# A change to a kernel

A Trainium2 kernel in raw Bass. Each change is traced through the code before it is run; then its result is given, and at the end why.

## The inputs

From the reference program:

~~~python
kernel_name = 'mk_decoder_postln_d1_seqx_r4_97d4a1'
~~~

The reference program's inputs, by name, type and shape:

~~~text
x: float32 [32, 128, 1024]
ctx_4096: float32 [32, 128, 1024]
L0_attn_wq: float32 [1024, 1024]
L0_attn_wk: float32 [256, 1024]
L0_attn_wv: float32 [256, 1024]
L0_attn_wo: float32 [1024, 1024]
L0_xattn_weight: float32 [128, 128, 3]
L0_ffn_A: float32 [8, 16, 1024]
L0_ffn_B: float32 [8, 1024, 16]
L0_ffn_Wr: float32 [8, 1024]
L0_ffn_br: float32 [8]
~~~

## The kernel

This version passes the check below. Parts that the changes do not touch are left out, as marked.

~~~python
from contextlib import ExitStack
import numpy as np
import concourse.bass as bass
from concourse import mybir
F32 = mybir.dt.float32
F32R = mybir.dt.float32r
ALU = mybir.AluOpType
ACT = mybir.ActivationFunctionType
AX = mybir.AxisListType
B, S, D = 32, 128, 1024
P = 128
KT = D // P
HEADS, KVH, DH = 32, 8, 32
NU = 2
NI = KVH // NU
NJ = HEADS // KVH
NC = NU * NJ
HALF = DH // 2
BANK = 512
KV = KVH * DH
NG = 3
SLOTS = NG * KT
# ... lines 23 to 26 left out
LN_EPS = 1e-5
COS_EPS = 1e-8
MASKED = 1e30
TAPS = 3
# ... lines 31 to 39 left out
def after(t, per, k):
    return t * per + k
def arrivals(t, par):
    return (t - par) * (16 // 2) + 16
def wait(eng, sem, count):
    if isinstance(count, int) and count <= 0:
        return
    eng.wait_ge(sem, count)
def valid(t):
    return not isinstance(t, int) or 0 <= t < B
def at_step(t, n):
    return isinstance(t, int) and t == n
def steps(eng, step, first, last, lead, tail):
    lo, hi = first + lead, last - tail + 1
    assert lo % 2 == 0 and hi % 2 == 0
    for t in range(first, lo):
        step(t, t % 2)
    with eng.Fori(lo // 2, hi // 2) as i:
        step(i * 2, 0)
        step(i * 2 + 1, 1)
    for t in range(hi, last + 1):
        step(t, t % 2)
def later_weights(weights):
    lo = weights[:, NG * KT * BANK:2 * NG * KT * BANK]
    both = weights[:].rearrange("p (l m) -> p l m", l=2)
    rest = KT * D + D
    return (both[:, :, 0:KT * D].rearrange("p l (t n) -> p l t n", t=KT),
            both[:, :, KT * D:rest],
            lo[:, rest:rest + 2 * TAPS * P].rearrange("p (l n) -> p l n", l=2))
def build(nc, xT, x, ctx_in, wqkv, wo, wx, wa, wb, br, rope, mask, ident, out):
    ot_dram = nc.dram_tensor("ot_scratch", [B, P, D], F32, kind="Internal").ap()
    cs_dram = nc.dram_tensor("cs_scratch", [B, 2, D], F32, kind="Internal").ap()
    sim_dram = nc.dram_tensor("sim_scratch", [B, len(SIM_TABLE), D + SIM_PAD], F32, kind="Internal").ap()
    with ExitStack() as both:
        weights = both.enter_context(nc.sbuf_tensor("weights", [P, 2 * NG * KT * BANK], F32R))
        raw = both.enter_context(nc.sbuf_tensor("raw", [P, 2, D], F32))
        halves = both.enter_context(nc.sbuf_tensor("halves", [P, 2, 2, KT, S], F32R))
        wo_ps = [both.enter_context(nc.psum_tensor(f"wo_ps{n}", [P, BANK], F32)) for n in range(2)]
        xn0 = both.enter_context(nc.sbuf_tensor("xn0", [P, D], F32))
        kept = both.enter_context(nc.sbuf_tensor("kept", [P, D // 4 + BANK], F32))
        att = both.enter_context(nc.sbuf_tensor("att", [P, TAPS, D], F32))
        handoff = (
            xn0, [both.enter_context(nc.semaphore(f"xn_in{n}")) for n in range(2)],
            [both.enter_context(nc.semaphore(f"o_in{n}")) for n in range(2)],
            both.enter_context(nc.semaphore("o_hi")),
            both.enter_context(nc.semaphore("o_lo")),
            both.enter_context(nc.semaphore("wo_done")),
            [both.enter_context(nc.semaphore(f"ot_out{n}")) for n in range(NU)],
            both.enter_context(nc.semaphore("ot_read")),
            both.enter_context(nc.semaphore("sim_made")),
            both.enter_context(nc.semaphore("sim_out")),
            both.enter_context(nc.semaphore("added0")),
            both.enter_context(nc.semaphore("counted0")),
            both.enter_context(nc.sbuf_tensor("y0", [P, D], F32)),
# ... lines 94 to 100 stand in the diff
        with ExitStack() as ctx:
            part2(nc, ctx, weights, raw, halves, wo_ps, handoff, x, wa, br, ident, ot_dram, sim_dram, out)
def part1(nc, ctx, weights, raw, halves, wo_ps, handoff, xT, ctx_in, wqkv, wo, wx, wb,
          rope, mask, ident, x, ot_dram, cs_dram, sim_dram):
    def sb(name, shape, dt=F32):
        return ctx.enter_context(nc.sbuf_tensor(name, shape, dt))
    def ps(name):
        return ctx.enter_context(nc.psum_tensor(name, [P, BANK], F32))
    def sem(name):
        return ctx.enter_context(nc.semaphore(name))
    w_sb = weights[:].rearrange("p (l g t n) -> p l g t n", l=2, g=NG, t=KT)
# ... lines 112 to 118 stand in the diff
    zero = sb("zero", [P, 1])
    rot1 = sb("rot1", [P, 2, BANK])
    rot2 = y0[:].rearrange("p (r n) -> p r n", r=2)
    qn = (xn0[:, BANK:D], xn0[:, 0:BANK])
    kx = [rot1[:, r, KV:BANK] for r in range(2)]
    v_new = sb("v_new", [P, 2, KV])
    v_t = sb("v_t", [P, 2, KV])
    qt = sb("qt", [P, NU, BANK])
    kt = sb("kt", [P, 2, KV])
# ... lines 128 to 133 left out
    blocks = sb("blocks", [P, NU, QB, NJ, NI, SB])
    pt = sb("pt", [P, NU, QB, NJ, NI, SB])
    ot = sb("ot", [P, NU, BANK])
    ctx_t = sb("ctx_t", [P, (CB + 1) * S])
    sq = xn1
# ... lines 139 to 143 left out
    pv_ps = ps("pv_ps")
# ... lines 145 to 148 left out
    set_up = sem("set_up")
# ... lines 150 to 153 left out
    qkv_done = sem("qkv_done")
# ... lines 155 to 167 left out
    p_in = [sem(f"p_in{u}") for u in range(NU)]
# ... lines 169 to 191 left out
    PIECES = NG * GP
    HD = D // 2
    block = ctx.enter_context(nc.Block())
# ... lines 195 to 198 left out
    def w_piece(n, part):
        return w_sb[:, part, n // GP, (n % GP) * WK:(n % GP + 1) * WK, :]
# ... lines 201 to 203 left out
    landing = [raw[:, 1], ctx_t[:, 0:D], raw[:, 0]]
# ... lines 205 to 207 left out
        src = landing[lands(n)]
        if n < KT:
            return [(src, wo_sb[:, 0, n], wo_sb[:, 1, n])]
        if n == KT + 1:
            return [(src, wb_sb[:, 0], wb_sb[:, 1])]
        return [(src[:, 0:TAPS * P], wx_sb[:, 0], wx_sb[:, 1])]
    def later_done(eng, n):
        by = n in BY_POOL
        wait(eng, later_lo[by], sum((m in BY_POOL) == by for m in range(n + 1)))
# ... lines 217 to 224 stand in the diff
            wait(sp, x_lo, after(t - 2, 2, 2))
            sp.dma_start(xraw[:, par], xT[t]).then_inc(x_in[par], 16)
        def load_ctx(t):
            wait(sp, sq_done, after(t - 1, 1, 1))
            wait(sp, nb_done, after(t - 1, 2, 2))
            first = ctx_in[t, 0, 0:1]
            sp.dma_start(ctx_t[:], bass.AP(tensor=first.tensor, offset=first.offset,
                                           ap=[[CB * S, P], [1, (CB + 1) * S]])).then_inc(c_in, 16)
        def move_v(t, par):
            wait(sp, pv_done, after(t - 2, NU, NU))
            wait(sp, rope_read, after(t, NG, 1))
            sp.dma_start(v_t[:, par], v_new[:, par]).then_inc(v_in, 16)
        def move_p(a, u):
            if at_step(a, 0):
                sp.wait_ge(set_up, 3)
            wait(sp, turned, after(a, NC, NJ * (u + 1)))
            if u == 1:
                wait(sp, pv_done, after(a - 1, NU, NU))
            for qb in range(QB):
                if at_step(a, B - 1) and u == 1 and qb == QB - 1:
                    continue
                for kb in range(qb + 1):
                    sp.dma_start(pt[kb * SB:(kb + 1) * SB, u, qb], blocks[qb * SB:(qb + 1) * SB, u, kb]
# ... lines 248 to 254 stand in the diff
        def load_later(n):
            if n == 0:
                wait(sp, x_lo, 2 * B)
            elif n == 1:
                wait(sp, sq_done, B)
                wait(sp, nb_done, 2 * B)
            elif n == 2:
                wait(sp, o_lo, 2)
            else:
# ... lines 264 to 271 left out
        def load_o(t):
            wait(sp, x_lo, 2 * (B - 1 + t))
            if t == 1:
                later_done(sp, KT - 2)
            for u in range(NU):
                wait(sp, ot_out[u], after(t, 16, 16))
            sp.dma_start(raw[:, t], ot_dram[t]).then_inc(o_in[t], 16)
        def load_third_o():
            later_done(sp, KT)
            for u in range(NU):
                wait(sp, ot_out[u], after(2, 16, 16))
            sp.dma_start(raw[:, 0], ot_dram[2]).then_inc(o_in[0], 16)
# ... lines 284 to 290 left out
        def store_zeros():
            sp.wait_ge(set_up, 1)
# ... lines 293 to 295 left out
        def store_sims():
# ... lines 297 to 300 left out
            sp.dma_start(sim_row(sim_dram, 2, 0), own).then_inc(own_out, 16)
# ... lines 302 to 313 left out
        def step(t, par):
# ... lines 315 to 319 left out
            if at_step(t, B - 2):
                load_o(0)
# ... lines 322 to 333 left out
            if at_step(t, LAST):
                store_sims()
                store_first_half(b)
                sp.wait_ge(own_out, 16)
                sp.wait_ge(sim_out, 16 * 6)
                start_att(sp, att, att_in, sim_dram, 0, 0)
            if at_step(t, B):
                load_later(7)
                load_later(8)
                load_o(1)
                wait(sp, q_turned, NU * B)
                sp.dma_start(xn0[:], x[0]).then_inc(xn_in[0], 16)
                sp.wait_ge(sq_done, B)
                sp.dma_start(xn1[:], x[1]).then_inc(xn_in[1], 16)
            if valid(a):
                wait(sp, pv_done, after(a - 1, NU, 1))
# ... lines 350 to 362 left out
            if at_step(t, B):
                load_later(9)
                load_third_o()
            if at_step(t, B - 2):
                load_later(0)
            if valid(b) and not at_step(t, LAST):
                store_first_half(b)
            if at_step(t, B):
                store_later_half(b)
# ... lines 372 to 378 stand in the diff
        def project(t, par, g, k):
            if g == 0 and k == 0:
                wait(pe, x_lo, after(t, 2, 2))
            if k == 0:
                wait(pe, rope_read, after(t, NG, g - 1))
            if isinstance(t, int) and t == 0 and k % WK == 0:
                pe.wait_ge(w_lo, g * GP + k // WK + 1)
            for n, (xl, wl) in enumerate(((0, 0), (0, 1), (1, 0))):
                mm = pe.matmul(qkv_ps[(par + g) % 2][:], xs[:, par, xl, k], w_sb[:, wl, g, k],
                               start=(k == 0 and n == 0), stop=(k == KT - 1 and n == 2))
            if k == KT - 1:
                mm.then_inc(qkv_done, 1)
        def turn_k(t, par):
            wait(pe, roped, after(t, NG, 1))
            wait(pe, qt_in, after(t - 1, NU, NU))
            for u in range(NU):
                mm = pe.transpose(turn_ps[:, u * P:(u + 1) * P], kx[par][:, u * P:(u + 1) * P], id_t[:])
            mm.then_inc(k_turned, 1)
        def turn_q(t, u):
            wait(pe, roped, after(t, NG, 2 + u))
            if u == 1:
                wait(pe, qt_in, after(t, NU, 1))
# ... lines 401 to 405 left out
        def score(a, par, u):
            wait(pe, qt_in, after(a, NU, u + 1))
# ... lines 408 to 416 left out
        def weigh(a, par, u):
# ... lines 418 to 420 left out
            wait(pe, ot_read, after(a, NU, u))
            for i in range(NI):
                g = NI * u + i
                mm = pe.matmul(pv_ps[32 * i:32 * i + 32, :].rearrange("d (j b q) -> d j b q", j=NJ, b=QB),
# ... lines 425 to 428 left out
        def project_out(t, n, k):
            if n == 0 and k == 0:
                wait(pe, o_lo, 2 * (t + 1))
            if t == 0 and n == 0:
                later_done(pe, k)
            if t == 0 and k == 0:
                wait(pe, rope_read, after(B - 1, NG, n + 2))
            if t == 1 and k == 0:
                wait(pe, added0, n + 1)
            for m, (ol, wl) in enumerate(((0, 0), (0, 1), (1, 0))):
                mm = pe.matmul(wo_ps[n][:], halves[:, t, ol, k], wo_sb[:, wl, k, n * BANK:(n + 1) * BANK],
                               start=(k == 0 and m == 0), stop=(k == KT - 1 and m == 2))
            if k == KT - 1:
                mm.then_inc(wo_done, 1)
        def step(t, par):
            a, b, c = t - 1, t - 2, t - 3
            if at_step(t, 0):
                pe.wait_ge(set_up, 2)
                for _ in range(WARM):
# ... lines 448 to 483 left out
    def _(dve):
        def rotate(t, par, g):
# ... lines 486 to 489 left out
            wait(dve, qkv_done, after(t, NG, g + 1))
            wait(dve, roped, after(t, NG, g - 1))
# ... lines 492 to 495 left out
            dve.tensor_tensor(o1, q3, cos, ALU.mult)
# ... lines 497 to 500 left out
            ins = dve.tensor_tensor(o2.rearrange("p h (z d) -> p h z d", z=2), swapped, sin, ALU.mult)
# ... lines 502 to 505 left out
        def mask_min(a, c):
            u, j = divmod(c, NJ)
            wait(dve, scored, after(a, NU, u + 1))
            wait(dve, expd, after(a, NC, c - 1))
            dve.sem_inc(held)
            for i in range(NI):
                ins = dve.tensor_tensor_reduce(sm[:, c % 2, i * P:(i + 1) * P], s_ps[i][:, j * P:(j + 1) * P],
                                               mask_t[:], 1.0, 3e38, ALU.add, ALU.min, smin[:, c % 2, i:i + 1])
# ... lines 514 to 525 left out
        def low_later(n):
            dve.wait_ge(later_hi, n + 1)
            for src, hi, lo in later_parts(n):
                ins = dve.tensor_tensor(lo, src, hi.bitcast(F32), ALU.subtract)
            ins.then_inc(later_lo[0], 1)
        def sum_neighbours(t):
            wait(dve, nb_done, after(t, 2, 2))
            wait(dve, cs_out, after(t, 16, 0))
            dve.tensor_reduce(csum[:, 1], nb[:].rearrange("p (j s) -> p j s", s=S), AX.X, ALU.add).then_inc(summed, 1)
        def neighbours_of_second():
            dve.wait_ge(c_in, 16 * 2)
            dve.wait_ge(summed, 1)
            dve.tensor_tensor(nb[:], ctx_t[:, 0:D], ctx_t[:, S:S + D], ALU.mult).then_inc(nb_done, 2)
        def add_first(half):
            cols = slice(half * BANK, (half + 1) * BANK)
            dve.wait_ge(wo_done, half + 1)
            dve.wait_ge(xn_in[0], 16)
            dve.wait_ge(roped, NG * B)
# ... lines 544 to 549 stand in the diff
        def cosines():
            dve.wait_ge(cos_step, 1)
            dve.tensor_tensor(right, norm[:, 0:QD], norm[:, 1:QD + 1], ALU.mult).then_inc(cos_step, 1)
            dve.tensor_tensor(own, norm[:, 0:QD], norm[:, 0:QD], ALU.mult).then_inc(cos_step, 1)
            dve.wait_ge(cos_step, 2)
            dve.tensor_tensor(right, right, nbs, ALU.mult).then_inc(sim_made, 1)
            dve.wait_ge(cos_step, 3)
            dve.tensor_tensor(own, own, sqs[:, 0:QD], ALU.mult).then_inc(sim_made, 1)
        for n in range(PIECES):
            dve.wait_ge(w_hi, n + 1)
            dve.tensor_tensor(w_piece(n, 1), stage(n), w_piece(n, 0).bitcast(F32), ALU.subtract).then_inc(w_lo, 1)
# ... lines 561 to 565 left out
        def step(t, par):
            a, b = t - 1, t - 2
            if at_step(t, 0):
                dve.wait_ge(x_hi, 2)
                dve.tensor_tensor(xs[:, 1, 1], xraw[:, 1], xs[:, 1, 0].bitcast(F32), ALU.subtract).then_inc(x_lo, 2)
# ... lines 571 to 595 left out
                    low_later((p - 4) // 3 * 2)
                if at_step(t, B) and p == 3:
                    dve.wait_ge(cs_in, 32)
                    dve.tensor_scalar(norm, sqs, COS_EPS * COS_EPS, None, ALU.max).then_inc(cs_bound, 1)
                if at_step(t, B) and p in (2, 4, 5):
                    low_later(p + 2)
                if at_step(t, B) and p == 7:
                    add_first(0)
            if at_step(t, LAST):
# ... lines 605 to 610 stand in the diff
        def high_x(t, par):
            wait(act, x_in[par], arrivals(t, par))
            wait(act, qkv_done, after(t - 2, NG, NG))
            nc.scalar.copy(xs[:, par, 0], xraw[:, par]).then_inc(x_hi, 1)
        def square(t):
            wait(act, c_in, after(t, 16, 16))
            wait(act, cs_out, after(t, 16, 0))
            for j in range(CB):
                cols = slice(j * S, (j + 1) * S)
                ins = nc.scalar.activation(sq[:, cols], ctx_t[:, cols], ACT.Square, accum_out=csum[:, 0, j:j + 1])
            ins.then_inc(sq_done, 1)
        def copy_q(t, u):
            wait(act, q_turned, after(t, NU, u + 1))
            wait(act, scored, after(t - 1, NU, u + 1))
            nc.scalar.copy(qt[:, u], turn_ps[:]).then_inc(qt_in, 1)
        def copy_k(t, par):
            wait(act, k_turned, after(t, 1, 1))
            wait(act, scored, after(t - 2, NU, NU))
            nc.scalar.copy(kt[:, par], turn_ps[:, 0:KV]).then_inc(kt_in, 1)
        def exponent(a, c):
            wait(act, masked, after(a, NC, c + 1))
            wait(act, scaled, after(a, NC, c - 1))
            wait(act, inverted, after(a, NC, c - 1))
            for i in range(NI):
                ins = nc.scalar.activation(pexp[:, c % 2, i * P:(i + 1) * P], sm[:, c % 2, i * P:(i + 1) * P],
                                           ACT.Exp, bias=smin[:, c % 2, i:i + 1], scale=-1.0,
                                           accum_out=psum_row[:, c % 2, i:i + 1])
# ... lines 638 to 646 stand in the diff
            act.wait_ge(pv_done, NU * (B - 1))
            for kb in range(QB):
                act.dma_start(pt[kb * SB:(kb + 1) * SB, 1, qb], blocks[qb * SB:(qb + 1) * SB, 1, kb]
                              ).then_inc(p_in[1], 16)
        def high_later(n):
            act.wait_ge(qkv_done, after(B - 1, NG, min(n // (KT // 2), 2) + 1))
            parts = later_parts(n)
            arrived = [m for m in range(n + 1) if lands(m) == lands(n)]
            act.wait_ge(later_in[lands(n)], 16 * sum(len(later_parts(m)) for m in arrived))
            for src, hi, _ in parts:
                ins = nc.scalar.copy(hi, src)
            ins.then_inc(later_hi, 1)
        high_x(0, 0)
# ... lines 660 to 670 stand in the diff
                act.dma_start(sim_row(sim_dram, n, 1), right).then_inc(sim_out, 16)
        def take_root():
            act.wait_ge(cs_in, 16 * 2)
# ... lines 674 to 682 stand in the diff
                copy_k(0, 0)
                high_x(1, 1)
                square(0)
                copy_q(0, 0)
                return
            if valid(t) and not at_step(t, 1):
                square(t)
            for p in range(NC):
                if p == 7 and at_step(t, LAST):
                    move_last_row()
                if p == 3 and valid(a):
                    copy_q(a, 1)
                if p == 2 and valid(t + 1):
                    high_x(t + 1, 1 - par)
                if p == 3 and valid(c) and not at_step(t, LAST):
                    read_ot(c, 1)
                if p == 5 and valid(b) and not at_step(t, LAST):
                    read_ot(b, 0)
                if p == 7 and at_step(t, LAST):
# ... lines 702 to 708 stand in the diff
                    copy_k(t, par)
                if p == 7 and valid(t):
                    copy_q(t, 0)
                if valid(a):
                    exponent(a, p)
                if at_step(t, 1) and p == 3:
                    square(1)
                if at_step(t, B - 1):
                    if p == 2:
                        high_out(0)
# ... lines 719 to 722 left out
                if at_step(t, B):
# ... lines 724 to 727 left out
                    if p == 6:
                        high_out(1)
# ... lines 730 to 733 left out
    def _(pool):
        def low_x(t, par, half):
            k = slice(half * KT // 2, (half + 1) * KT // 2)
            wait(pool, x_hi, after(t, 1, 1))
            pool.tensor_tensor(xs[:, par, 1, k], xraw[:, par, k], xs[:, par, 0, k].bitcast(F32),
                               ALU.subtract).then_inc(x_lo, 1)
        def neighbour(t, half):
            lo, hi = half * HD, (half + 1) * HD
            wait(pool, c_in, after(t, 16, 16))
            wait(pool, summed, after(t - 1, 1, 1))
            pool.tensor_tensor(nb[:, lo:hi], ctx_t[:, lo:hi], ctx_t[:, lo + S:hi + S], ALU.mult).then_inc(nb_done, 1)
        def add_k(t, par):
            r = par % 2
            wait(pool, rope_read, after(t, NG, 1))
            wait(pool, k_turned, after(t - 1, 1, 1))
            pool.tensor_tensor(kx[par], rot1[:, r, 0:KV], rot2[:, r, 0:KV], ALU.add).then_inc(roped, 1)
        def add_q(t, par, u):
            r = (par + 1 + u) % 2
            wait(pool, rope_read, after(t, NG, 2 + u))
            wait(pool, q_turned, after(t - 1, NU, u + 1))
            pool.tensor_tensor(qn[u][:], rot1[:, r], rot2[:, r], ALU.add).then_inc(roped, 1)
        def scale(a, c):
            wait(pool, inverted, after(a, NC, c + 1))
            wait(pool, turned, after(a, NC, c - 1))
# ... lines 758 to 765 stand in the diff
            pool.wait_ge(later_hi, n + 1)
            for src, hi, lo in later_parts(n):
                ins = pool.tensor_tensor(lo, src, hi.bitcast(F32), ALU.subtract)
            ins.then_inc(later_lo[1], 1)
        def low_out(t, half):
            cols = slice(half * HD, (half + 1) * HD)
            pool.wait_ge(o_hi, t + 1)
            hi, lo = (halves[:, t, part].rearrange("p t s -> p (t s)")[:, cols] for part in range(2))
            pool.tensor_tensor(lo, raw[:, t, cols], hi.bitcast(F32), ALU.subtract).then_inc(o_lo, 1)
        def step(t, par):
            a, b = t - 1, t - 2
            if at_step(t, 0):
                add_k(0, 0)
                pool.wait_ge(w_lo, PIECES - STAGES + STAGES // 2)
                pool.memset(pt[:], 0.0).then_inc(set_up, 1)
# ... lines 781 to 784 left out
            for p in range(NC):
# ... lines 786 to 800 left out
                    neighbour(t + 1, (p - 5) // 2)
                if at_step(t, B - 1):
                    if p in (3, 4):
                        low_out(0, p - 3)
                    if p in (6, 7):
                        low_later(1 + 2 * (p - 6))
                if at_step(t, B) and p in (3, 6):
                    low_later(p + 2)
                if at_step(t, B) and p == 7:
# ... lines 810 to 815 stand in the diff
    cols = slice(h * BANK, (h + 1) * BANK)
    for (first, last), row in zip(RUNS, (0, 2, 3)):
        sp.dma_start(att[first:last, :, cols],
                     sim_dram[t, row, cols].unsqueeze(0).unsqueeze(0).broadcast_to([last - first, TAPS, BANK])
                     ).then_inc(att_in[h], 16)
    rows = sim_dram[t, 0:TAPS, cols]
    both_edges = bass.AP(tensor=rows.tensor, offset=rows.offset, ap=[[2 * (D + SIM_PAD), 2]] + [list(d) for d in rows.ap])
    sp.dma_start(att[EDGES[0]:EDGES[1] + 1:EDGES[1] - EDGES[0], :, cols], both_edges).then_inc(att_in[h], 16)
def sim_row(sim_dram, n, shift):
# ... lines 825 to 827 left out
def part2(nc, ctx, weights, raw, halves, wo_ps, handoff, x, wa, br, ident, ot_dram, sim_dram, out):
    def sb(name, shape, dt=F32):
        return ctx.enter_context(nc.sbuf_tensor(name, shape, dt))
    def ps(name):
        return ctx.enter_context(nc.psum_tensor(name, [P, BANK], F32))
    def sem(name):
        return ctx.enter_context(nc.semaphore(name))
    wo_sb, wb_sb, wx_sb = later_weights(weights)
    wx_sb = wx_sb.rearrange("p l (k o) -> p l k o", k=TAPS)
# ... lines 837 to 843 stand in the diff
    y3 = sb("y3", [P, D])
    x1 = sb("x1", [P, 2, D + 2])
    prod = sb("prod", [P, PB, BANK])
    prods = sb("prods", [P, PB, 2, BANK], F32R)
    late = sb("late", [P, 2, 2, D])
    xt = sb("xt", [P, KT, S])
    wa_t = sb("wa_t", [P, KT * LOWW])
    br_t = sb("br_t", [P, H])
    id_t = sb("id2_t", [P, P])
    part_t = oraw[:, 1, BANK:BANK + P]
    logit = sb("logit", [P, H])
    nmax = sb("nmax", [P, 1])
    gate = sb("gate", [P, H])
    gsum = sb("gsum", [P, 1])
# ... lines 858 to 867 stand in the diff
    ffn_ps = [ps("ffn_ps0"), ps("ffn_ps1")]
    consts_in = sem("consts2_in")
# ... lines 870 to 878 stand in the diff
    prod_lo = sem("prod_lo")
    last_lo = sem("last_lo")
    part_made = sem("part_made")
    first_normed = sem("first_normed")
    late_normed = sem("late_normed")
    xt_late = sem("xt_late")
    scaled_out = sem("scaled_out")
    summed_out = sem("summed_out")
    conv_done = sem("conv_done")
    x2_turned = sem("x2_turned")
    xt_in = sem("xt_in")
    low_done = sem("low_done")
    low_step = sem("low_step")
    gate_in = sem("gate_in")
    gate_done = sem("gate_done")
    gated_done = sem("gated_done")
    low_turned = sem("low_turned")
    lt_hi = sem("lt_hi")
# ... lines 897 to 903 stand in the diff
    LEAD, TAIL = 6, 5
# ... lines 905 to 911 stand in the diff
        return wo_ps if at_step(t, B - 2) else conv_ps if at_step(t, B - 1) else ffn_ps
    def ffn_out(t):
        return ffn_ps if at_step(t, B - 2) else ffn_place(t)
    def third(t):
        return 0 if at_step(t, B - 2) else 1 if at_step(t, B - 1) else 2
    def third_added(t, half):
        return after(t - 2 if at_step(t, B - 1) else t, 2, half + 1)
    def third_y(t):
        return yz[1] if at_step(t, B - 1) else y3
    def conv_at(t):
        return FIRST_CONV_AT if at_step(t, 0) else CONV_AT
    def own_home(t, m):
        return at_step(t, B - 1) and m >= PB
    def lt_home(t, part):
        return os_t[:, 1, 1, part] if at_step(t, B - 1) else lt[:, part]
# ... lines 927 to 931 left out
    def prods_home(t, m, part):
        if own_home(t, m):
            both = os_t[:, (m - PB) // 2, (m - PB) % 2].rearrange("p t s -> p (t s)")
            return both[:, part * BANK:(part + 1) * BANK]
        return prods[:, m % PB, part]
    block = ctx.enter_context(nc.Block())
    @block.sync
    def _(sp):
        def load_o(t, par):
            wait(sp, o_lo, after(t - 2, 2, 2))
            sp.dma_start(oraw[:, par], ot_dram[t]).then_inc(o_in[par], 16)
        def load_xn(t, par):
            wait(sp, added[0], after(t - 2, 2, 2))
            sp.dma_start(xn[par][:], x[t]).then_inc(xn_in[par], 16)
        def load_att(t, h):
# ... lines 947 to 959 stand in the diff
                load_xn(t + 1, 1 - par)
            if valid(t) and not at_step(t, 0):
                load_att(t, 0)
            if at_step(t, 1):
                sp.dma_start(id_t[:], ident).then_inc(consts_in, 16)
                sp.dma_start(br_t[:], br).then_inc(consts_in, 16)
                sp.dma_start(wa_t[:], wa).then_inc(consts_in, 16)
            if valid(t - 3):
# ... lines 968 to 981 left out
    def _(pe):
        def project(t, par, n, k):
            if n == 0 and k == 0:
                wait(pe, o_lo, after(t, 2, 2))
# ... lines 986 to 990 left out
            if k == KT - 1:
                mm.then_inc(wo_done, 1)
# ... lines 993 to 1073 left out
        for _ in range(WARM):
# ... lines 1075 to 1081 left out
        reduce_rank(B - 2)
        carry_x2(B - 2, 0, 0)
        carry_x2(B - 2, 0, 1)
        turn_low(B - 2)
        turn_x2(B - 1, 1, 0)
        turn_x2(B - 1, 1, 1)
        reduce_rank(B - 1)
        expand(B - 2)
        turn_low(B - 1)
# ... lines 1091 to 1099 stand in the diff
                wait(dve, wo_done, after(t, 2, half + 1))
                if half == 0:
                    wait(dve, xn_in[par], arrivals(t, par))
                dst = yz[0][:, cols]
                ins = dve.tensor_tensor(dst, wo_ps[half][:], xn[par][:, cols], ALU.add)
            elif n == 1:
                wait(dve, conv_done, after(t, UNITS, TAPS * (half + 1)))
                wait(dve, normed[1], after(t - 1, 1, 1))
                dst = yz[1][:, cols]
                ins = dve.tensor_tensor(dst, conv_ps[half][:], x1[:, par, 1 + half * BANK:1 + (half + 1) * BANK], ALU.add)
            else:
# ... lines 1111 to 1116 left out
                ins = dve.scalar_tensor_tensor(dst, ffn_place(t)[half][:], FFN_SCALE, x2[:, par, cols], ALU.mult, ALU.add)
# ... lines 1118 to 1132 left out
        def average(t, n):
# ... lines 1134 to 1136 left out
            dve.bn_aggr(mv[own][:], stats[own][:]).then_inc(averaged[n], 1)
            dve.wait_ge(averaged[n], after(t, 1, 1))
            dve.tensor_scalar(nmean[own][:], mv[own][:, 0:1], -1.0, None, ALU.mult)
            dve.tensor_scalar(var[own][:], mv[own][:, 1:2], LN_EPS / FFN_SCALE ** 2 if n == 2 and at_step(t, B - 2) else LN_EPS,
                              None, ALU.add).then_inc(var_done[n], 1)
        def multiply(t, par, m):
            h, k = divmod(m, TAPS)
            if k == 0:
                wait(dve, att_in[h], after(t, 64, 64))
            if own_home(t, m):
                wait(dve, o_lo, 2 * ((m - PB) // 2 + B - 1))
# ... lines 1148 to 1153 left out
            dve.tensor_tensor(prod_home(t, m), att[:, k, h * BANK:(h + 1) * BANK],
                              x1[:, par, h * BANK + k:h * BANK + k + BANK], ALU.mult).then_inc(prod_done, 1)
        def rest_last(m):
            dve.wait_ge(prod_hi, after(B - 1, UNITS, m + 1))
            dve.tensor_tensor(prods_home(B - 1, m, 1), prod_home(B - 1, m), prods_home(B - 1, m, 0).bitcast(F32),
                              ALU.subtract).then_inc(last_lo, 1)
        def make_part():
            dve.wait_ge(consts_in, 48)
            dve.tensor_scalar(part_t[:], id_t[:], 1.0 / FFN_SCALE, None, ALU.mult).then_inc(part_made, 1)
        def normalise3_late(t, par):
            cols = slice(BANK, D)
            dve.wait_ge(shifted[2], t + 1)
            dve.wait_ge(stored[par], arrivals(t, par) - 16)
            dve.tensor_scalar(res[:, par, cols], third_y(t)[:, cols], rstd[third(t)][:], shift[third(t)][:],
                              ALU.mult, ALU.add).then_inc(late_normed, 1)
        def route(t):
# ... lines 1170 to 1172 left out
            dve.tensor_tensor(logit[:], ffn_place(t)[0][:, HR:LOWW], br_t[:], ALU.add).then_inc(low_step, 1)
            dve.wait_ge(low_step, after(t, LOWCHAIN, 1))
            dve.tensor_reduce(nmax[:], logit[:], AX.X, ALU.max, negate=True).then_inc(gate_in, 1)
        def gate_low(t):
# ... lines 1177 to 1179 left out
            dve.scalar_tensor_tensor(gated[:].rearrange("p (h r) -> p h r", h=H),
                                     ffn_place(t)[0][:, 0:HR].rearrange("p (h r) -> p h r", h=H), grec[:],
                                     gate[:].unsqueeze(2).broadcast_to([P, H, R]),
                                     ALU.mult, ALU.mult).then_inc(gated_done, 1)
# ... lines 1184 to 1187 left out
                            ).then_inc(xt_late, 1)
        def low_lt(t):
            wait(dve, lt_hi, after(t, 1, 1))
            dve.tensor_tensor(lt_home(t, 1), ffn_place(t)[1][:, 0:S], lt_home(t, 0).bitcast(F32), ALU.subtract).then_inc(lt_lo, 1)
        def step(t, par):
            c, f, z = t - 1, t - 2, t - 3
            if valid(c):
                if not at_step(c, 0):
                    add(c, 1 - par, 0, 1)
# ... lines 1197 to 1203 stand in the diff
                add(z, 1 - par, 2, 1)
            if valid(c):
                multiply(c, 1 - par, 0)
            if valid(f):
                add(f, par, 1, 1)
                count(f, 1, 1)
                average(f, 1)
            if valid(c):
                multiply(c, 1 - par, 1)
# ... lines 1213 to 1218 left out
            if valid(t) and not at_step(t, 0):
                add(t, par, 0, 0)
                count(t, 0, 0)
            if valid(c):
                multiply(c, 1 - par, 3)
                multiply(c, 1 - par, 4)
                add(c, 1 - par, 1, 0)
# ... lines 1226 to 1233 left out
        add(B - 1, 1, 0, 1)
# ... lines 1235 to 1237 left out
        add(B - 2, 0, 1, 1)
# ... lines 1239 to 1248 left out
        add(B - 1, 1, 1, 0)
        count(B - 1, 1, 0)
        add(B - 1, 1, 1, 1)
# ... lines 1252 to 1266 left out
        for half in range(2):
            add(B - 1, 1, 2, half)
# ... lines 1269 to 1272 left out
    def _(act):
        def high_o(t, par):
            wait(act, o_in[par], arrivals(t, par))
            wait(act, wo_done, after(t - 2, 2, 2))
            nc.scalar.copy(os_t[:, par, 0].rearrange("p t s -> p (t s)"), oraw[:, par]).then_inc(o_hi, 1)
        def high_prod(t, m):
            wait(act, prod_done, after(t, UNITS, m + 1))
            if own_home(t, m):
                wait(act, wo_done, 2 * ((m - PB) // 2 + B - 1))
            else:
                wait(act, conv_done, after(t, UNITS, m - PB + 1))
            nc.scalar.copy(prods_home(t, m, 0), prod_home(t, m)).then_inc(prod_hi, 1)
        def halves_of(t):
            return ((0, BANK), (BANK, D)) if at_step(t, B - 1) else ((0, D),)
        def normalise1(t, par):
            wait(act, shifted[0], after(t, 1, 1))
            for lo, hi in halves_of(t):
                ins = nc.scalar.activation(x1[:, par, 1 + lo:1 + hi], yz[0][:, lo:hi], ACT.Identity, bias=shift[0][:],
                                           scale=rstd[0][:])
                if hi < D:
                    ins.then_inc(first_normed, 1)
            ins.then_inc(normed[0], 1)
        def normalise2(t, par):
            wait(act, shifted[1], after(t, 1, 1))
            for lo, hi in halves_of(t):
                ins = nc.scalar.activation(x2[:, par, lo:hi], yz[1][:, lo:hi], ACT.Identity, bias=shift[1][:],
                                           scale=rstd[1][:])
                if hi < D:
                    ins.then_inc(first_normed, 1)
            ins.then_inc(normed[1], 1)
        def copy_x2(t, n):
            wait(act, x2_turned, after(t, 2, n + 1))
            wait(act, low_done, after(t - 1, 1, 1))
            nc.scalar.copy(xt[:, n * NJ:(n + 1) * NJ].rearrange("p t s -> p (t s)"),
# ... lines 1307 to 1311 left out
        def high_lt(t):
            wait(act, low_turned, after(t, 1, 1))
            if at_step(t, B - 1):
                wait(act, wo_done, 2 * B)
            else:
                wait(act, ffn_done, after(t - 1, 2, 2))
            nc.scalar.copy(lt_home(t, 0), ffn_place(t)[1][:, 0:S]).then_inc(lt_hi, 1)
# ... lines 1319 to 1323 left out
        def normalise3(t, par):
            wait(act, shifted[2], after(t, 1, 1))
            wait(act, stored[par], arrivals(t, par) - 16)
            for half in range(2 if at_step(t, B - 2) else 1):
                cols = slice(half * BANK, (half + 1) * BANK if third(t) < 2 else D)
                src = ffn_out(t)[half][:] if at_step(t, B - 2) else third_y(t)[:, cols]
                ins = nc.scalar.activation(res[:, par, cols], src, ACT.Identity, bias=shift[third(t)][:],
                                           scale=rstd[third(t)][:])
            ins.then_inc(normed[2], 1)
        def step(t, par):
            c, f, z = t - 1, t - 2, t - 3
            early = not at_step(t, 0) and not at_step(t, 1)
            if valid(t + 1) and early:
# ... lines 1337 to 1344 stand in the diff
                high_prod(c, 1)
            if valid(f):
                normalise2(f, par)
            if valid(c):
                high_prod(c, 2)
            if valid(z):
                normalise3(z, 1 - par)
            if valid(f):
                copy_x2(f, 0)
# ... lines 1354 to 1387 left out
    def _(pool):
        def low_o(t, par, half):
            cols = slice(half * D // 2, (half + 1) * D // 2)
            wait(pool, o_hi, after(t, 1, 1))
            hi, lo = (os_t[:, par, part].rearrange("p t s -> p (t s)")[:, cols] for part in range(2))
            pool.tensor_tensor(lo, oraw[:, par, cols], hi.bitcast(F32), ALU.subtract).then_inc(o_lo, 1)
        def invert_root(t, n):
            own = third(t) if n == 2 else n
            wait(pool, var_done[n], after(t, 1, 1))
            if own == n:
                wait(pool, normed[n], after(t - 1, 1, 1))
            pool.tensor_tensor(rstd[own][:], var[own][:], power[:], ALU.pow).then_inc(rstd_done[n], 1)
            pool.wait_ge(rstd_done[n], after(t, 1, 1))
            pool.tensor_tensor(shift[own][:], nmean[own][:], rstd[own][:], ALU.mult).then_inc(shifted[n], 1)
        def low_prod(t, m):
            wait(pool, prod_hi, after(t, UNITS, m + 1))
            pool.tensor_tensor(prods[:, m % PB, 1], prod[:, m % PB], prods[:, m % PB, 0].bitcast(F32),
                               ALU.subtract).then_inc(prod_lo, 1)
        def add_out(t, par, half):
# ... lines 1407 to 1421 stand in the diff
                low_prod(c, 0)
            if valid(f):
                invert_root(f, 1)
            if valid(c):
                low_prod(c, 1)
            if valid(z):
                invert_root(z, 2)
            if valid(c):
                low_prod(c, 2)
            if valid(t + 1) and early:
                low_o(t + 1, 1 - par, 1)
# ... lines 1433 to 1452 left out
def kernel(**inputs):
# ... lines 1454 to 1456 left out
    heads = (NU, NI, NJ, DH)
    q = f["L0_attn_wq"].reshape(*heads, D).transpose(0, 2, 1, 3, 4).reshape(D, D)
    cols = np.concatenate([f["L0_attn_wk"], f["L0_attn_wv"], q]).reshape(NG, BANK, KT, P)
# ... lines 1460 to 1483 left out
~~~

## The check

Each version is built for the chip and then run in the instruction-level simulator with its race detector on. The run must end, and the outputs must be finite and agree with the reference within bounds. A version can fail by a data race, a semaphore race, a deadlock, NaN or inf, wrong values, a read of memory that it has not written, or a refusal by the build. The simulator fills memory that was never written with NaN and refuses most reads of bytes that still belong to an earlier tile. The race detector takes semaphore waits and drains, with what follows from them, as order. Queue order serves between TensorE's matmuls and transposes, except in the row-tile case below; on another engine it does not order a compute instruction's write after an earlier compute instruction's read, whatever the distance. It also counts as data races, when nothing orders them, two engines on one PSUM bank and 32-partition quadrant, reads included; two matmuls from different row tiles of one tiling mode into one bank and quadrant; and two Pool instructions in which different Q7 cores both read or both write the same 16 partitions, the cores being counted from each operand's start partition. A wait on an engine's compute instruction covers its earlier compute instructions. Most reads of SBUF or PSUM bytes last written under another tensor's name are refused, padding included.

## Change 1, to the kernel above

~~~diff
--- before.py
+++ after.py
@@ -94,7 +94,12 @@
             both.enter_context(nc.sbuf_tensor("stats0", [P, 2, 6], F32)),
             both.enter_context(nc.sbuf_tensor("xn1", [P, D], F32)),
             (kept[:, 0:D // 4], kept[:, D // 4:]),
-            att, [both.enter_context(nc.semaphore(f"att_in{n}")) for n in range(2)])
+            att, [both.enter_context(nc.semaphore(f"att_in{n}")) for n in range(2)],
+            both.enter_context(nc.semaphore("own_out")),
+            both.enter_context(nc.sbuf_tensor("mv0", [P, 2], F32)),
+            both.enter_context(nc.sbuf_tensor("moments", [P, 4, 3], F32)),
+            both.enter_context(nc.sbuf_tensor("power", [P, 1], F32)),
+            [both.enter_context(nc.semaphore(n)) for n in ("averaged0", "var_done0", "rstd_done0", "shifted0")])
         with ExitStack() as ctx:
             part1(nc, ctx, weights, raw, halves, wo_ps, handoff, xT, ctx_in, wqkv, wo, wx, wb,
                   rope, mask, ident, x, ot_dram, cs_dram, sim_dram)
@@ -112,7 +117,8 @@
     xraw = raw[:].rearrange("p a (t s) -> p a t s", t=KT)
     xs = halves
     (xn0, xn_in, o_in, o_hi, o_lo, wo_done, ot_out, ot_read, sim_made, sim_out,
-     added0, counted0, y0, stats0, xn1, kept, att, att_in) = handoff
+     added0, counted0, y0, stats0, xn1, kept, att, att_in, own_out,
+     mv0, moments, power, first_steps) = handoff
     rope_t = sb("rope_t", [P, 2, 2, 1, DH])
     mask_t = sb("mask_t", [P, S])
     id_t = sb("id_t", [P, P])
@@ -217,8 +223,8 @@
     QD = D // 4
     sqs, nbs, norm = nb[:, 0:QD + 1], nb[:, QD + 1:2 * QD + 1], nb[:, 2 * QD + 1:3 * QD + 2]
     own = rot1[:, 0, 0:QD]
-    own_out = sem("own_out")
     right, ot_last = kept
+    ot_first = xn0[:, BANK:D]
     @block.sync
     def _(sp):
         def load_x(t, par):
@@ -248,7 +254,9 @@
                                  ).then_inc(p_in[u], 16)
         def store_first_half(b):
             wait(sp, ot_read, after(b, NU, 1))
-            sp.dma_start(ot_dram[b, :, 0:BANK], ot[:, 0]).then_inc(ot_out[0], 16)
+            if at_step(b, B - 1):
+                sp.wait_ge(ot_out[0], 16 * (B - 1))
+            sp.dma_start(ot_dram[b, :, 0:BANK], ot_first if at_step(b, B - 1) else ot[:, 0]).then_inc(ot_out[0], 16)
         def store_later_half(b):
             wait(sp, ot_read, after(b, NU, 2))
             sp.dma_start(ot_dram[b, :, BANK:D], ot[:, 1]).then_inc(ot_out[1], 16)
@@ -372,7 +380,6 @@
             if at_step(t, B - 1):
                 load_later(4)
         steps(sp, step, 0, LAST, LEAD, TAIL)
-        sp.wait_ge(ot_out[0], 16 * B)
         sp.wait_ge(ot_out[1], 16 * (B - 1))
     @block.tensor
     def _(pe):
@@ -544,6 +551,17 @@
             dve.tensor_tensor(y0[:, cols], wo_ps[half][:], xn0[:, cols], ALU.add).then_inc(added0, 1)
             dve.wait_ge(added0, half + 1)
             dve.bn_stats(stats0[:, half], y0[:, cols]).then_inc(counted0, 1)
+        def low_third_out():
+            dve.wait_ge(o_hi, 3)
+            hi, lo = (halves[:, 0, part].rearrange("p t s -> p (t s)") for part in range(2))
+            dve.tensor_tensor(lo, raw[:, 0], hi.bitcast(F32), ALU.subtract).then_inc(o_lo, 2)
+        def average_first():
+            averaged0, var_done0 = first_steps[0:2]
+            dve.wait_ge(counted0, 2)
+            dve.bn_aggr(mv0[:], stats0[:]).then_inc(averaged0, 1)
+            dve.wait_ge(averaged0, 1)
+            dve.tensor_scalar(moments[:, 2, 0:1], mv0[:, 0:1], -1.0, None, ALU.mult)
+            dve.tensor_scalar(moments[:, 0, 0:1], mv0[:, 1:2], LN_EPS, None, ALU.add).then_inc(var_done0, 1)
         def invert_norms():
             dve.wait_ge(root, 1)
             dve.reciprocal(norm, norm).then_inc(cos_step, 1)
@@ -605,6 +623,8 @@
                 invert_norms()
                 cosines()
                 add_first(1)
+                average_first()
+                low_third_out()
         steps(dve, step, 0, LAST, LEAD, TAIL)
     @block.scalar
     def _(act):
@@ -638,9 +658,13 @@
             ins.then_inc(expd, 1)
         def read_ot(a, u):
             wait(act, pv_done, after(a, NU, u + 1))
-            if not (at_step(a, B - 1) and u == 1):
-                wait(act, ot_out[u], after(a, 16, 0))
-            nc.scalar.copy(ot_last if at_step(a, B - 1) and u == 1 else ot[:, u], pv_ps[:]).then_inc(ot_read, 1)
+            if at_step(a, B - 1):
+                if u == 0:
+                    act.wait_ge(added0, 2)
+                nc.scalar.copy((ot_first, ot_last)[u], pv_ps[:]).then_inc(ot_read, 1)
+                return
+            wait(act, ot_out[u], after(a, 16, 0))
+            nc.scalar.copy(ot[:, u], pv_ps[:]).then_inc(ot_read, 1)
         def move_last_row():
             qb = QB - 1
             act.wait_ge(turned, NC * B)
@@ -660,11 +684,6 @@
         for n in range(PIECES):
             act.wait_ge(w_in[n % STAGES], 16 * (n // STAGES + 1))
             nc.scalar.copy(w_piece(n, 0), stage(n)).then_inc(w_hi, 1)
-        def load_fourth_o():
-            act.wait_ge(o_lo, 4)
-            for u in range(NU):
-                act.wait_ge(ot_out[u], 16 * 4)
-            act.dma_start(raw[:, 1], ot_dram[3]).then_inc(o_in[1], 16)
         def store_sims():
             act.wait_ge(sim_made, 1)
             for n in (0, 1):
@@ -674,9 +693,13 @@
             act.wait_ge(cs_bound, 1)
             nc.scalar.activation(norm, norm, ACT.Sqrt).then_inc(root, 1)
         def high_out(t):
-            act.wait_ge(o_in[t], 16)
-            act.wait_ge(qkv_done, after(B - 2 + t, NG, NG))
-            nc.scalar.copy(halves[:, t, 0].rearrange("p t s -> p (t s)"), raw[:, t]).then_inc(o_hi, 1)
+            act.wait_ge(o_in[t % 2], 16 * (t // 2 + 1))
+            if t < 2:
+                act.wait_ge(qkv_done, after(B - 2 + t, NG, NG))
+            else:
+                act.wait_ge(wo_done, 2 * (t - 1))
+                act.wait_ge(o_lo, 2 * t)
+            nc.scalar.copy(halves[:, t % 2, 0].rearrange("p t s -> p (t s)"), raw[:, t % 2]).then_inc(o_hi, 1)
         def step(t, par):
             a, b, c = t - 1, t - 2, t - 3
             if at_step(t, 0):
@@ -702,7 +725,7 @@
                     store_sims()
                     read_ot(b, 0)
                     high_later(9)
-                    load_fourth_o()
+                    high_out(2)
                 if p == 7 and (at_step(t, B) or at_step(t, LAST)):
                     read_ot(b, 1)
                 if p == 6 and valid(t):
@@ -758,8 +781,15 @@
             pool.tensor_tensor(pn[:, c % 2].rearrange("p (i s) -> p i s", i=NI),
                                pexp[:, c % 2].rearrange("p (i s) -> p i s", i=NI),
                                prec[:, c % 2].unsqueeze(2).broadcast_to([P, NI, S]), ALU.mult).then_inc(scaled, 1)
+        def invert_root_first():
+            _, var_done0, rstd_done0, shifted0 = first_steps
+            pool.wait_ge(var_done0, 1)
+            pool.tensor_tensor(moments[:, 1, 0:1], moments[:, 0, 0:1], power[:], ALU.pow).then_inc(rstd_done0, 1)
+            pool.wait_ge(rstd_done0, 1)
+            pool.tensor_tensor(moments[:, 3, 0:1], moments[:, 2, 0:1], moments[:, 1, 0:1], ALU.mult).then_inc(shifted0, 1)
         pool.memset(zero[:], 0.0).then_inc(set_up, 1)
         pool.memset(sm[:, 0], 0.0).then_inc(set_up, 1)
+        pool.memset(power[:], -0.5)
         low_x(0, 0, 0)
         low_x(0, 0, 1)
         def low_later(n):
@@ -810,6 +840,7 @@
                     low_out(1, 0)
             if at_step(t, LAST):
                 low_out(1, 1)
+                invert_root_first()
                 low_later(9)
         steps(pool, step, 0, LAST, LEAD, TAIL)
 def start_att(sp, att, att_in, sim_dram, t, h):
@@ -837,7 +868,8 @@
     PB = 3
     oraw, os_t = raw, halves
     (xn0, xn_in, o_in, o_hi, o_lo, wo_done, ot_out, ot_read, sim_made, sim_out,
-     added0, counted0, y0, stats0, xn1, kept, att, att_in) = handoff
+     added0, counted0, y0, stats0, xn1, kept, att, att_in, own_out,
+     mv0, moments, power, first_steps) = handoff
     right, ot_last = kept
     xn = (xn0, xn1)
     yz = (y0, sb("y1", [P, D]))
@@ -858,10 +890,8 @@
     grec = sb("grec", [P, 1])
     gated = sb("gated", [P, HR])
     lt = sb("lt", [P, 2, S], F32R)
-    power = sb("power", [P, 1])
     stats = [stats0] + [sb(f"stats{n}", [P, 2, 6]) for n in range(1, 3)]
-    mv = [sb(f"mv{n}", [P, 2]) for n in range(3)]
-    moments = sb("moments", [P, 4, 3])
+    mv = [mv0] + [sb(f"mv{n}", [P, 2]) for n in range(1, 3)]
     var, rstd, nmean, shift = ([moments[:, m, n:n + 1] for n in range(3)] for m in range(4))
     x2, res = late[:, 0], late[:, 1]
     conv_ps = [ps("conv_ps0"), ps("conv_ps1")]
@@ -870,9 +900,9 @@
     set_up = sem("set_up2")
     added = [added0] + [sem(f"added{n}") for n in range(1, 3)]
     counted = [counted0] + [sem(f"counted{n}") for n in range(1, 3)]
-    averaged = [sem(f"averaged{n}") for n in range(3)]
-    var_done = [sem(f"var_done{n}") for n in range(3)]
-    rstd_done = [sem(f"rstd_done{n}") for n in range(3)]
+    averaged = [first_steps[0]] + [sem(f"averaged{n}") for n in range(1, 3)]
+    var_done = [first_steps[1]] + [sem(f"var_done{n}") for n in range(1, 3)]
+    rstd_done = [first_steps[2]] + [sem(f"rstd_done{n}") for n in range(1, 3)]
     normed = [sem(f"normed{n}") for n in range(3)]
     prod_done = sem("prod_done")
     prod_hi = sem("prod_hi")
@@ -897,7 +927,7 @@
     lt_lo = sem("lt_lo")
     ffn_done = sem("ffn_done")
     held = sem("held2")
-    shifted = [sem(f"shifted{n}") for n in range(3)]
+    shifted = [first_steps[3]] + [sem(f"shifted{n}") for n in range(1, 3)]
     stored = [sem("stored0"), sem("stored1")]
     last_stored = sem("last_stored")
     LAST = B + 2
@@ -905,7 +935,7 @@
     UNITS = 2 * TAPS
     SLOTS2 = 2 * KT
     CONV_AT = (13, 13, 13, 20, 20, 20)
-    FIRST_CONV_AT = (15, 16, 17, 18, 19, 20)
+    FIRST_CONV_AT = (16, 17, 18, 19, 20, 21)
     LOWCHAIN = 2
     WARM = 8
     def ffn_place(t):
@@ -947,13 +977,15 @@
             wait(sp, prod_done, after(t - 1, UNITS, TAPS * (h + 1)))
             start_att(sp, att, att_in, sim_dram, t, h)
         load_att(0, 1)
+        load_o(3, 1)
         def step(t, par):
             if at_step(t, 0):
                 sp.wait_ge(ot_read, NU * B)
                 sp.dma_start(ot_dram[B - 1, :, BANK:D], ot_last).then_inc(ot_out[1], 16)
             if at_step(t, 4):
-                for u in range(NU):
-                    sp.wait_ge(ot_out[u], 16 * B)
+                sp.wait_ge(ot_out[1], 16 * B)
+            if at_step(t, 1):
+                sp.wait_ge(ot_out[0], 16 * B)
             if valid(t + 2) and not at_step(t, 0) and not at_step(t, 1):
                 load_o(t + 2, par)
             if valid(t + 1) and not at_step(t, 0):
@@ -1091,9 +1123,9 @@
         expand(B - 1)
     @block.vector
     def _(dve):
-        dve.memset(power[:], -0.5).then_inc(set_up, 1)
         dve.memset(x1[:, :, 0:1], 0.0).then_inc(set_up, 1)
         dve.memset(x1[:, :, D + 1:D + 2], 0.0).then_inc(set_up, 1)
+        dve.wait_ge(set_up, 2)
         def add(t, par, n, half):
             cols = slice(half * BANK, (half + 1) * BANK)
             if n == 0:
@@ -1197,7 +1229,7 @@
                     count(c, 0, 1)
             if valid(z):
                 low_lt(z)
-            if valid(c):
+            if valid(c) and not at_step(c, 0):
                 average(c, 0)
             if valid(z):
                 add(z, 1 - par, 2, 0)
@@ -1337,8 +1369,6 @@
                 high_o(t + 1, 1 - par)
             if valid(z):
                 high_lt(z)
-            if at_step(t, 1):
-                high_o(2, 0)
             if valid(c):
                 normalise1(c, 1 - par)
                 high_prod(c, 0)
@@ -1407,15 +1437,11 @@
             cols = slice(half * BANK, (half + 1) * BANK)
             pool.wait_ge(scaled_out, 2 * (t - B + 3) + half + 1)
             pool.tensor_tensor(third_y(t)[:, cols], third_y(t)[:, cols], x2[:, par, cols], ALU.add).then_inc(summed_out, 1)
-        pool.wait_ge(set_up, 3)
         def step(t, par):
             c, f, z = t - 1, t - 2, t - 3
             early = not at_step(t, 0) and not at_step(t, 1)
-            if valid(c):
+            if valid(c) and not at_step(c, 0):
                 invert_root(c, 0)
-            if at_step(t, 1):
-                low_o(2, 0, 0)
-                low_o(2, 0, 1)
             if valid(t + 1) and early:
                 low_o(t + 1, 1 - par, 0)
             if valid(c):
~~~

### Trace

1. Diff, in order.
- Handoff gains `own_out`, `mv0`, `moments`, `power`, and four semaphores `averaged0`, `var_done0`, `rstd_done0`, `shifted0`.
- `ot_first = xn0[:, BANK:D]` becomes the home of the last item's first output half. `store_first_half(B-1)` gains a wait on `ot_out[0]`, and the closing `ot_out[0]` wait of part 1 goes.
- Vector gains `low_third_out` (raw[:,0], halves[:,0], `o_lo` +2) and `average_first`.
- Scalar: `read_ot(B-1, 0)` waits `added0` 2, `load_fourth_o` goes, and `high_out` is generalised so `high_out(2)` runs.
- Pool: `power` memset and `invert_root_first`.
- Part 2: shared tensors, `load_o(3, 1)` up front, split `ot_out` waits, `set_up` now 2 and waited by Vector, average/invert of item 0 dropped, `high_o(2)`/`low_o(2)` dropped, `FIRST_CONV_AT` shifted by one.

2. `ot_first` against xn0's other users. xn0 receives x[0] at sp step B, and `add_first(1)` reads columns 512:1024 before `added0` becomes 2. `read_ot(B-1, 0)` has `act.wait_ge(added0, 2)`, so the Vector read and, through `xn_in[0]`, the DMA write both precede the Scalar write. The store waits `ot_read` >= 2*31+1 = 63, which is exactly this copy.

3. Is the store still reading xn0 when part 2 overwrites it? Part 1 no longer waits for 16*B. The first later write is `load_xn(2, 0)`, issued at sp step 1, and `sp.wait_ge(ot_out[0], 16 * B)` stands earlier in that step. Part 2 does not add item 0 again, so nothing reads xn0 as x[0]. The DMA is finished before the overwrite.

4. `ot_out[0]` as a semaphore. Stores b=0..30 give 496. Scalar's old wait for 496 is gone, and sp now waits 16*31 = 496 before issuing the 32nd. That also covers the earlier DMA reads of `ot[:, 0]` before its space is released. The final wait is 512. No two stores in flight can jointly meet a value waited for here.

5. `high_out(2)`: `o_in[0]` >= 16*(1+1) = 32 (o(0), then o(2)); `wo_done` >= 2, so `project_out(0, ·)` has left halves[:,0]; `o_lo` >= 4, so both items' low parts are done. For t = 0 and 1 the new formula gives 16 on `o_in[t]`, as before. `high_later(9)` stays ahead of it. Its landing buffer is chosen by a line left out, and its place is unchanged.

6. `low_third_out` waits `o_hi` 3, hence `high_out(2)`. It writes halves[:,0,1] after PE's reads (through `wo_done` 2) and after Pool's `low_out(0)` (through `o_lo` 4). Shapes are [128,1024] on both inputs, starting at partition 0 in SBUF. Can `o_lo` be met by the wrong engine? Pool's four increments come first, because Scalar requires 4 before `o_hi` 3; Vector's +2 makes 6. PE's wait for item 1 is 4 and item 2's is `after(2,2,2)` = 6. The count stays unambiguous.

7. Fourth o: `load_o(3, 1)` waits `o_lo` >= 4, which covers readers of raw[:,1]. ot_dram[3] was written by stores sp has already waited for (496 on both semaphores). `o_in[1]` becomes 32, and `high_o(3,1)` waits (3-1)*8+16 = 32. `load_o(4,0)` waits `o_lo` 6, so `low_third_out`'s read of raw[:,0] is over. `high_o(4,0)` waits 4*8+16 = 48 on `o_in[0]`: 16+16+16.

8. Statistics of item 0. `bn_aggr` waits `counted0` 2; the two `tensor_scalar` follow `averaged0` 1. The second carries `var_done0`, which covers the first. Pool computes rstd, waits its own `rstd_done0`, then writes shift. Moments rows are var 0, rstd 1, nmean 2, shift 3, as in part 2's unpacking, column 0. `normalise1(0)` waits `shifted[0]` >= 1, now the handed semaphore. Item 1 then waits `averaged[0]` 2, consistent with `after(1,1,1)`.

9. `power` is memset on Pool with no increment. Its reader on Pool comes after `var_done0`, whose chain runs through `added0`, `wo_done`, PE's `o_lo` wait and later Pool instructions. A wait on those covers the memset. The Trainium skill warns that consecutive Pool instructions are not a barrier between Q7 cores; here a semaphore chain lies between, and each partition is on its own core anyway.

10. Part 2 `set_up`: two memsets of x1's edge columns, then `dve.wait_ge(set_up, 2)` on the engine whose `multiply` reads them. The removed Pool wait for 3 protected `power`, now made in part 1. Any other user of `set_up2` would be in lines left out.

11. Is there a cycle at LAST? `read_ot(B-1,0)` needs `added0` 2, which needs `wo_done` 2. `weigh(B-1,1)` on PE waits `ot_read` 63. If PE reached that before finishing `project_out(0,1)`, nothing would move. PE's slot order is left out. The weights 0..7 are ready during step B, `add_first(0)` runs there, and `weigh(B-1,1)` needs `move_last_row` late in LAST; `project_out(1,·)` must also follow `project_out(0,1)`. These suggest the safe order, without printing it.

12. Other waits at LAST: Vector does `cosines`, `add_first(1)`, `average_first`, then waits `o_hi` 3. Scalar does `store_sims` (fed by `cosines`), `read_ot` (fed by `add_first(1)`), `high_later(9)`, `high_out(2)` (fed by Pool's `low_out(1,1)`, which precedes `invert_root_first`). Pool waits `var_done0`, made before Vector blocks on `o_hi`. This part is acyclic.

13. y0 reuse: `add(1, ·, 0, 0)` stands after `multiply(0, ·, 0)` in Vector's step 1, whose operand x1 comes from `normalise1(0)`; part of its waits is left out, and the diff does not change that order.

14. `FIRST_CONV_AT` ends at 21 while `CONV_AT` ends at 20. The loop bound is in lines left out; SLOTS2 + UNITS would be 22, which would admit 21, but that cannot be confirmed. SBUF growth in part 1 is 60 bytes before padding, and the total cannot be formed from the printed allocations.

15. Weighing. The printed waits close every moved access. The riskiest new one is Scalar's write of xn0[:, 512:1024] and its store across the boundary, closed by `added0` 2 and by the `ot_out[0]` wait at sp step 1. The residual risks are the hidden PE order (step 11) and slot 21 (step 14), both of which would hang. The forecast is a pass.

Verdict before the run: it passes the check (chance of passing: 80 in 100).

### Result

The version passed the check. It also gave the right result on a Trainium2 chip.

## Why change 1 passed

A near version failed with a semaphore race:

~~~text
SemaphoreRace: DVE (I-2963) increments semaphore 105:o_lo from 4 to 6 and is not ordered after PE (I-1841)'s wait for it >= 4, which can be met by Pool (I-4264) (incremented it to 4) and also by this update: on hardware the wait may pass after either.
~~~

From that version to this one:

~~~diff
--- before.py
+++ after.py
@@ -699,4 +699,5 @@
             else:
                 act.wait_ge(wo_done, 2 * (t - 1))
+                act.wait_ge(o_lo, 2 * t)
             nc.scalar.copy(halves[:, t % 2, 0].rearrange("p t s -> p (t s)"), raw[:, t % 2]).then_inc(o_hi, 1)
         def step(t, par):
~~~

The place most easily broken is `o_lo`, which two engines now raise in the same stretch. Pool's `low_out` adds four in all, and Vector's new `low_third_out` adds two at once. PE's `project_out` waits `2 * (t + 1)`, which is 4 for item 1, and is likely the wait in the message.

In the near version `high_out(2)` waited for `o_in[0]` at 32 and `wo_done` at 2. These cover the load and the products of item 0. Nothing there makes Vector's +2 follow Pool's last `low_out(1, 1)`. The message says as much: PE's wait for 4 can be met by Pool's increment to 4 and also by Vector's update from 4 to 6. Had Vector come while the count stood below 4, PE could have read item 1's low half unfinished.

The added `act.wait_ge(o_lo, 2 * t)` waits for 4 before Scalar raises `o_hi` to 3. `low_third_out` waits for that 3, so Vector's increment follows all four of Pool's, and only Pool's can meet the wait for 4. The rule, that an increment which a wait did not count and which can also meet it must be ordered after the wait or after the increments it counted, is inferred from the message; the ordering comes from the code. This version passed the check and gave the right result on the chip. The near version on a chip: not run.

The trace in hindsight. The forecast was right. Step 6 decided it: it asked whether the wrong engine could meet a wait on `o_lo` and closed this with Scalar's wait for 4 before `o_hi` reaches 3. Step 5 had quoted that wait. Step 11 rested on PE's left-out order and step 14 on a left-out loop bound; the pass settles that neither hangs in this version. Step 15 named the write to `xn0` as riskiest, while the near version's fault lay in the `o_lo` count that step 6 had closed.

To carry over. When a change lets a second engine raise a semaphore that another engine has been raising, take each count still waited for and find the wait that puts the new increment after the old ones that meet it, or after the waiting instruction itself; in this kernel the waits for the buffers did not do that.
